# A change to a kernel

A Trainium2 kernel in raw Bass. Each change is traced through the code before it is run; then its result is given, and at the end why.

## The inputs

From the reference program:

~~~python
kernel_name = 'mk_audio_tower_d1_tok_audfeat256_r4_b0be01'
~~~

The reference program's inputs, by name, type and shape:

~~~text
x: float32 [8, 750, 64]
L0_tok_W_in: float32 [2, 64, 64]
L0_tok_b_in: float32 [2, 64]
L0_tok_W_out: float32 [2, 64, 64]
L0_tok_b_out: float32 [2, 64]
L0_tok_core_diag: float32 [64]
L0_tok_conv_filter: float32 [15]
L0_attn_Wq: float32 [64, 64]
L0_attn_Wk: float32 [64, 64]
L0_attn_Wv: float32 [64, 64]
L0_attn_Wo: float32 [64, 64]
L0_ffn_gate_w: float32 [64, 16]
L0_ffn_gate_b: float32 [16]
L0_ffn_w1: float32 [16, 64, 128]
L0_ffn_b1: float32 [16, 128]
L0_ffn_w2: float32 [16, 128, 64]
L0_ffn_b2: float32 [16, 64]
L0_ffn_gamma: float32 [64]
L0_ffn_beta: float32 [64]
~~~

## The kernel

This version passes the check below. Parts that the changes do not touch are left out, as marked.

~~~python
from contextlib import ExitStack
import concourse.bass as bass
from concourse import mybir
F32 = mybir.dt.float32
F32R = mybir.dt.float32r
I32 = mybir.dt.int32
ALU = mybir.AluOpType
ACT = mybir.ActivationFunctionType
AX = mybir.AxisListType
# ... lines 10 to 20 stand in the diff
EPS = 1e-5
class Signal:
    def __init__(self, sem, per, unit=1):
        self.sem, self.per, self.unit = sem, per, unit
    def after(self, g, k):
        return (self.per * g + k) * self.unit
def audio_tower(nc, x, w_in, b_in, w_out, b_out, core, filt, wq, wk, wv, wo,
                gate_w, gate_b, w1, b1, w2, b2, gamma, beta, out):
    B, T, D = x.shape
    TO = out.shape[1]
    E, _, F = w1.shape
    NG = B // PAIR
    NT = T // TOK
# ... lines 34 to 40 stand in the diff
    with ctx:
        def sb(name, shape, dt=F32):
            return ctx.enter_context(nc.sbuf_tensor(name, shape, dt))
        def bank(name):
            return ctx.enter_context(nc.psum_tensor(name, [P, 512], F32))
        def sem(name):
            return ctx.enter_context(nc.semaphore(name))
        def signal(name, per=1, unit=1):
            return Signal(sem(name), per, unit)
        ident = sb("ident", [P, P])
# ... lines 51 to 63 left out
        wo_s = sb("wo_s", [D, D])
        wo_t = sb("wo_t", [D, D])
        w_qk = sb("w_qk", [P, P])
        w_vo = sb("w_vo", [P, P])
        minus_half = sb("minus_half", [TOK, NJ])
        causal_cap = sb("causal_cap", [TOK, TOK])
        row_pos = sb("row_pos", [TOK, NR], I32)
        row_cnt = sb("row_cnt", [TOK, NR])
# ... lines 72 to 86 stand in the diff
        b2_mean = sb("b2_mean", [NJ * E, 1])
        b2_cent = sb("b2_cent", [NJ * E, D])
# ... lines 89 to 95 left out
        xn1 = [sb(f"xn1_{i}", [TOK, NJ, D]) for i in range(NG)]
        def by_tile(buf):
            return buf[0:TOK, :].rearrange("p (c n) -> p c n", c=NT)
        xn1_t = sb("xn1_t", [P, TO])
        q_t = sb("q_t", [P, TO])
        v_s = sb("v_s", [TOK, NR, P])
# ... lines 102 to 121 stand in the diff
        h2_beta = sb("h2_beta", [TOK, NJ, D])
        y_out = sb("y_out", [TOK, NJ, D])
        cent = {k: sb(f"cent_{k}", [TOK, NJ, D]) for k in "TAF"}
        csq = {k: sb(f"csq_{k}", [TOK, NJ, D]) for k in "TAF"}
        stat = {k: sb(f"stat_{k}", [TOK, 3, NJ]) for k in "TAF"}
        z = [[bank("z00"), bank("z01")], [bank("z10"), bank("z11")]]
        y = [bank("y0"), bank("y1")]
        a0, a1 = bank("a0"), bank("a1")
# ... lines 130 to 136 left out
        ld_turn = sem("ld_turn")
        ld_b2 = sem("ld_b2")
        ld_last = sem("ld_last")
        ld_filt = sem("ld_filt")
# ... lines 141 to 150 stand in the diff
        turned = sem("turned")
        turned_ready = sem("turned_ready")
# ... lines 153 to 158 left out
        small = sem("small")
        w1_ready = sem("w1_ready")
# ... lines 161 to 174 left out
        hres_ready = signal("hres_ready")
# ... lines 176 to 178 left out
        ln_rstd = {k: signal(f"ln_rstd_{k}") for k in "TAF"}
        ln_done = {k: signal(f"ln_done_{k}") for k in "TAF"}
# ... lines 181 to 184 left out
        v_ready = signal("v_ready")
        logit_done = signal("logit_done", PAIR)
# ... lines 187 to 195 stand in the diff
        gates_made = signal("gates_made")
# ... lines 197 to 209 stand in the diff
        h2_beta_ready = signal("h2_beta_ready")
# ... lines 211 to 223 stand in the diff
                ("T", 2, 1), ("T", 3, 0), ("T", 1, 4), ("S", 0, 6), ("A", 0, 0), ("T", 2, 2), ("T", 3, 1),
# ... lines 225 to 240 stand in the diff
        def walk(stages):
            for kind, g, s in plan:
                if kind in stages:
                    stages[kind](g, s)
        block = ctx.enter_context(nc.Block())
        halves = [slice(0, HT), slice(HT, T)]
# ... lines 247 to 253 left out
        def _(sp):
            def load_x(g):
                for b in range(PAIR):
                    src = x[PAIR * g + b].rearrange("(c p) d -> p c d", p=TOK)
                    sp.dma_start(x_in[g % 2][:, :, b, :], src).then_inc(x_in_ready[g], 16)
# ... lines 259 to 275 stand in the diff
                    view = y_out[:].rearrange("p (r b) d -> p r b d", b=PAIR)
                    for b in range(PAIR):
                        dst = out[PAIR * g + b].rearrange("(r p) d -> p r d", p=TOK)
                        sp.dma_start(dst, view[:, :, b, :]).then_inc(stored.sem, 16)
            load_x(0)
            load_x(1)
            sp.wait_ge(zeroed, 1)
            for b in range(PAIR):
# ... lines 284 to 300 stand in the diff
            sp.wait_ge(stored.sem, stored.after(NG - 1, PAIR))
        @block.scalar
        def _(act):
# ... lines 304 to 307 left out
            for rows, v in ((vec_rows[0:2], b_in), (vec_rows[2:4], b_out), (vec_rows[4:5], core.unsqueeze(0))):
                n = v.shape[0]
                act.dma_start(rows, v.unsqueeze(1).broadcast_to([n, PAIR, D])).then_inc(ld_vec, 16)
            act.dma_start(bias_last[:], b_out[0].unsqueeze(0).partition_broadcast(TOK).broadcast_to([TOK, PAIR, D]))\
                .then_inc(ld_bias, 16)
            def square(k, g):
                act.wait_ge(ln_cent[k].sem, ln_cent[k].after(g, 1))
                act.activation(csq[k][:], cent[k][:], ACT.Square).then_inc(ln_sq[k].sem, 1)
            def setup(_, s):
                if s == 0:
# ... lines 318 to 326 stand in the diff
                    done, dst, said = {1: (mm1, buf_b_g, tanh1), 2: (mm2, buf_a_g, tanh2), 3: (mm3, buf_a_g, tanh3)}[s]
                    bias = vec_cols[:, (0, 1, 3)[s - 1]:(0, 1, 3)[s - 1] + 1]
                    for h in range(2):
                        act.wait_ge(done.sem, done.after(g, h + 1))
                        act.activation(dst[:, halves[h]], banks[h][:, 0:HT], ACT.Tanh,
                                       bias=bias).then_inc(said.sem, 1)
# ... lines 333 to 344 left out
            def stage_a(g, s):
# ... lines 346 to 348 left out
                elif s == 1:
                    act.wait_ge(qv_done.sem, qv_done.after(g, 1))
                    act.copy(q_t[:], a0[:, 0:TO]).then_inc(qt_ready.sem, 1)
                    act.wait_ge(qv_done.sem, qv_done.after(g, 2))
                    act.copy(v_s[:].rearrange("p r n -> p (r n)"), a1[0:TOK, 0:NR * P]).then_inc(v_ready.sem, 1)
                elif s in (2, 3):
                    b = s - 2
                    act.wait_ge(logit_done.sem, logit_done.after(g, b + 1))
                    act.activation(attn[:, b, TOK:TO], a0[0:TOK, TOK:TO], ACT.Relu).then_inc(off_ready.sem, 1)
                    act.wait_ge(diag_ready.sem, diag_ready.after(g, NR * b + 1))
                    act.activation(attn[:, b, TO + TOK:TO + 2 * TOK], a1[0:TOK, TOK:2 * TOK],
                                   ACT.Relu).then_inc(off_ready.sem, 1)
# ... lines 361 to 369 stand in the diff
                elif s == 12:
                    act.wait_ge(gates_turned.sem, gates_turned.after(g, 1))
                    if g:
                        act.wait_ge(gates_out.sem, gates_out.after(g - 1, NR))
                    act.copy(gates_t[:], a1[0:NJ * E, 0:TOK]).then_inc(gates_t_ready.sem, 1)
            def stage_f(g, s):
                if s == 0:
                    act.wait_ge(y_added.sem, y_added.after(g, E))
                    act.copy(y_t[:], y[g % 2][:, 0:TO]).then_inc(yt_ready.sem, 1)
# ... lines 379 to 394 stand in the diff
            made = [0]
            def chain(ins):
                made[0] += 1
                ins.then_inc(pool_chain, 1)
# ... lines 399 to 401 left out
            nc.gpsimd.affine_select(out=ident[:], in_=ident[:], compare_op=ALU.not_equal, fill=1.0, base=0,
                                    pattern=[[-1, P]], channel_multiplier=1).then_inc(const_pool, 1)
            nc.gpsimd.memset(filt_row[:], 0.0).then_inc(zeroed, 1)
            pool.wait_ge(zeroed, 2)
            pool.dma_start(filt_row[0:1, MID:MID + TAPS], filt.unsqueeze(0)).then_inc(ld_filt, 16)
            nc.gpsimd.memset(w_qk[:], 0.0).then_inc(zeroed, 1)
            nc.gpsimd.memset(w_vo[:], 0.0).then_inc(zeroed, 1)
            chain(nc.gpsimd.memset(causal_cap[:], BIG))
            nc.gpsimd.affine_select(out=causal_cap[:], in_=causal_cap[:], compare_op=ALU.is_ge, fill=0.0, base=0,
                                    pattern=[[1, TOK]], channel_multiplier=-1).then_inc(const_pool, 1)
            pool.wait_ge(ld_filt, 16)
            pool.dma_start(filt_pad[:], filt_row[:]).then_inc(ld_filt, 16)
# ... lines 414 to 421 stand in the diff
            for b in range(PAIR):
                chain(nc.gpsimd.memset(centring[b * D:(b + 1) * D, b * D:(b + 1) * D], -1.0 / D))
            nc.gpsimd.tensor_tensor(centring[:], centring[:], ident[:], ALU.add).then_inc(centring_ready, 1)
            pool.wait_ge(ld_filt, 32)
# ... lines 426 to 440 stand in the diff
                                        ALU.pow).then_inc(ln_rstd[k].sem, 1)
            def stage_t(g, s):
                if s == 7:
                    inverse_root("T", g)
            def stage_a(g, s):
                if s == 6:
                    inverse_root("A", g)
            def stage_f(g, s):
                if s == 0:
                    if g == 0:
                        pool.wait_ge(ld_last, 32)
                    pool.wait_ge(ln_cent["A"].sem, ln_cent["A"].after(g, 1))
                    if g:
                        pool.wait_ge(y_out_ready.sem, y_out_ready.after(g - 1, 1))
                    nc.gpsimd.tensor_tensor(h2_beta[:], h2[g % 3][:], beta_b[:].broadcast_to([TOK, NJ, D]),
# ... lines 456 to 472 stand in the diff
                def __init__(self, sig):
                    self.sig, self.k, self.g = sig, 0, None
                def at(self, g):
# ... lines 476 to 479 left out
                def __call__(self, ins):
                    self.k += 1
                    ins.then_inc(self.sig.sem, 1)
# ... lines 483 to 486 left out
            def center(k, g, src):
                link, st = chains[k].at(g), stat[k]
# ... lines 489 to 492 left out
            def variance(k, g):
                link, st = chains[k].at(g), stat[k]
# ... lines 495 to 498 left out
            def normalise(k, g, dst):
                dve.wait_ge(ln_rstd[k].sem, ln_rstd[k].after(g, 1))
                nc.vector.tensor_tensor(dst[:], cent[k][:], wide(stat[k][:, 2, :]), ALU.mult).then_inc(ln_done[k].sem, 1)
            def setup(_, s):
                if s == 8:
                    dve.wait_ge(vec_turned, 2)
                    dve.wait_ge(ld_out, 32)
                    nc.vector.scalar_tensor_tensor(out=core_abs[:], in0=vec_cols[:, 4:5], scalar=-1.0, in1=vec_cols[:, 4:5],
                                                   op0=ALU.mult, op1=ALU.max).then_inc(core_ready, 1)
                    dve.wait_ge(core_ready, 1)
                    nc.vector.tensor_scalar(w_tok[:, 3, :], w_tok[:, 3, :], core_abs[:, 0:1], None,
                                            ALU.mult).then_inc(core_ready, 1)
# ... lines 511 to 517 stand in the diff
                    for b in range(PAIR):
                        r = slice(b * D, (b + 1) * D)
                        nc.vector.tensor_copy(w_qk[r, r], a1[r, 0:D]).then_inc(prod_ready, 1)
                        nc.vector.tensor_copy(w_vo[r, r], a1[r, 128:128 + D]).then_inc(prod_ready, 1)
                elif s == 3:
                    dve.wait_ge(const_pool, 1)
                    nc.vector.tensor_reduce(own_tile[:], ident[0:NJ * E, 0:NJ * E].rearrange("p (j e) -> p j e", j=NJ),
                                            AX.X, ALU.add).then_inc(b2_diag_ready, 1)
                elif s == 4:
                    dve.wait_ge(b2_diag_ready, 1)
                    dve.wait_ge(b2_rows, 1)
                    rows = a0[0:NJ * E, 256:256 + D]
# ... lines 530 to 535 left out
                    nc.vector.tensor_tensor(b2_diag[:], b2_cent[:].unsqueeze(1).broadcast_to([NJ * E, NJ, D]),
                                            own_tile[:].unsqueeze(2).broadcast_to([NJ * E, NJ, D]),
                                            ALU.mult).then_inc(b2_diag_ready, 1)
# ... lines 539 to 541 left out
                        nc.vector.tensor_copy(conv_w[:, k, :], conv_block(k)).then_inc(conv_w_ready, 1)
                elif s == 6:
# ... lines 544 to 557 stand in the diff
                        dve.wait_ge(x_turned.sem, x_turned.after(g, h + 1))
                        nc.vector.tensor_copy(buf_a[g][:, halves[h]], banks_of(g)[h][:, 0:HT]).then_inc(xt_ready.sem, 1)
                elif s == 2:
                    for h in range(2):
                        dve.wait_ge(tanh2.sem, tanh2.after(g, h + 1))
                        nc.vector.tensor_tensor(buf_b[g][:, halves[h]], buf_a[g][:, halves[h]], buf_a[g][:, halves[h]],
                                                ALU.mult).then_inc(squared.sem, 1)
                elif s == 4:
# ... lines 566 to 568 left out
                    for h in range(2):
                        dve.wait_ge(mm4.sem, mm4.after(g, h + 1))
                        sums = banks_of(g)[h][0:TOK, 0:NR * P].rearrange("p (c n) -> p c n", c=NR)
# ... lines 572 to 580 left out
            def pick_a(link, values, best):
                link(nc.vector.tensor_reduce(best, values, AX.X, ALU.max))
                link(nc.vector.tensor_tensor(work[:, 0], values, wide(best, E), ALU.is_equal))
            def pick_b(link, chosen):
                link(nc.vector.tensor_tensor(work[:, 1], work[:, 0], prio[:].broadcast_to([TOK, NJ, E]), ALU.mult))
                link(nc.vector.tensor_reduce(top[:, 4, :], work[:, 1], AX.X, ALU.max))
                link(nc.vector.tensor_tensor(chosen, work[:, 1], wide(top[:, 4, :], E), ALU.is_equal))
# ... lines 588 to 593 stand in the diff
                    for o, src in ((TO, a1[0:TOK, 0:TOK]), (0, a0[0:TOK, 0:TOK]),
                                   (TO + 2 * TOK, a0[0:TOK, TO:TO + TOK])):
                        if o == 0:
                            dve.wait_ge(off_ready.sem, off_ready.after(g, 2 * b + 1))
                        nc.vector.scalar_tensor_tensor(out=attn[:, b, o:o + TOK], in0=src, scalar=0.0,
                                                       in1=causal_cap[:], op0=ALU.max,
                                                       op1=ALU.min).then_inc(diag_ready.sem, 1)
                elif s == 4:
                    dve.wait_ge(ctx_done.sem, ctx_done.after(g, 1))
                    for r in range(NR):
                        js = slice(PAIR * r, PAIR * (r + 1))
                        ins = nc.vector.scalar_tensor_tensor(
                            out=h2[g % 3][:, js, :].rearrange("p j d -> p (j d)"), in0=a0[0:TOK, r * P:(r + 1) * P],
                            scalar=row_inv[:, r:r + 1], in1=hres[g][:, js, :].rearrange("p j d -> p (j d)"),
                            op0=ALU.mult, op1=ALU.add)
                    link(ins)
                elif s == 5:
                    center("A", g, h2[g % 3])
# ... lines 612 to 631 stand in the diff
                    pick_b(link, pick2[:])
                elif s == 11:
                    dve.wait_ge(exp_ready.sem, exp_ready.after(g, 1))
                    link(nc.vector.tensor_scalar(top[:, 5, :], top[:, 3, :], 1.0, None, ALU.add))
                    link(nc.vector.reciprocal(top[:, 6, :], top[:, 5, :]))
# ... lines 637 to 639 left out
                    nc.vector.tensor_tensor(gates[:], work[:, 0], work[:, 1], ALU.add).then_inc(gates_made.sem, 1)
# ... lines 641 to 644 left out
            def stage_f(g, s):
                link = chains["F"].at(g)
                if s == 2:
                    dve.wait_ge(y_turned.sem, y_turned.after(g, 1))
                    nc.vector.tensor_tensor(cent["F"][:].rearrange("p j d -> p (j d)"), y[g % 2][0:TOK, 0:NJ * D],
                                            y_base[g % 2][:].rearrange("p j d -> p (j d)"),
                                            ALU.add).then_inc(ln_cent["F"].sem, 1)
                elif s == 3:
                    variance("F", g)
                elif s == 4:
                    if g == 0:
                        dve.wait_ge(ld_last, 32)
                    dve.wait_ge(ln_cent["F"].sem, ln_cent["F"].after(g, 1))
                    link(nc.vector.tensor_tensor(scaled[:], cent["F"][:], gamma_b[:].broadcast_to([TOK, NJ, D]), ALU.mult))
                    dve.wait_ge(ln_rstd["F"].sem, ln_rstd["F"].after(g, 1))
                    link(nc.vector.tensor_tensor(yn[:], scaled[:], wide(stat["F"][:, 2, :]), ALU.mult))
                    dve.wait_ge(h2_beta_ready.sem, h2_beta_ready.after(g, 1))
                    if g:
                        dve.wait_ge(stored.sem, stored.after(g - 1, PAIR))
# ... lines 664 to 677 stand in the diff
            mm = nc.tensor.matmul
            pe.wait_ge(const_pool, 1)
            def setup(_, s):
                if s == 8:
                    pe.wait_ge(ld_vec, 48)
# ... lines 683 to 693 stand in the diff
                    mm(a1[:, 128:128 + D], wv2[:].rearrange("p b d -> p (b d)"), wo_t[:],
                       start=True, stop=True).then_inc(prod_done, 1)
                elif s == 4:
                    pe.wait_ge(ld_b2, 16)
                    pe.wait_ge(const_pool, 8)
                    mm(a0[0:NJ * E, 256:256 + D], rep6[:].rearrange("p j e -> p (j e)"), b2_s[:],
                       start=True, stop=True).then_inc(b2_rows, 1)
            def stage_t(g, s):
                banks = banks_of(g)
                if s == 0:
                    pe.wait_ge(x_in_ready[g], 16 * PAIR)
                    if g == 3:
                        pe.wait_ge(hres_ready.sem, hres_ready.after(0, 1))
                    for c in range(NT):
                        ins = nc.tensor.transpose(banks[c // NR][:, c % NR * TOK:(c % NR + 1) * TOK],
# ... lines 709 to 711 left out
                elif s in (1, 2, 3):
# ... lines 713 to 716 left out
                    src, ready, said = {1: (buf_a, xt_ready, mm1), 2: (buf_b, tanh1, mm2), 3: (buf_b, squared, mm3)}[s]
# ... lines 718 to 721 left out
                elif s == 4:
                    for c in range(NT):
                        if c % NR == 0:
                            pe.wait_ge(tanh3.sem, tanh3.after(g, c // NR + 1))
                        ins = mm(banks[c // NR][0:TOK, c % NR * P:(c % NR + 1) * P],
# ... lines 727 to 729 left out
                elif s == 5:
# ... lines 731 to 733 left out
                    for r in range(NR):
                        cs = [c for c in range(2 * r - 1, 2 * r + 3) if 0 <= c < NT]
                        for c in cs:
                            ins = mm(banks[0][0:TOK, r * P:(r + 1) * P], conv_w[:, c - 2 * r + 1, :],
                                     by_tile(buf_a[g])[:, c, :], start=c == cs[0], stop=c == cs[-1])
                    ins.then_inc(conv_done.sem, 1)
            def stage_a(g, s):
                if s == 0:
                    pe.wait_ge(ln_done["T"].sem, ln_done["T"].after(g, 1))
# ... lines 743 to 746 left out
                    for r in range(NR):
                        ins = nc.tensor.transpose(a0[:, r * TOK:(r + 1) * TOK],
# ... lines 749 to 751 left out
                elif s == 1:
# ... lines 753 to 758 left out
                    for r in range(NR):
                        ins = mm(a1[0:TOK, r * P:(r + 1) * P], xn1_t[:, r * TOK:(r + 1) * TOK], w_vo[:],
                                 start=True, stop=True)
                    ins.then_inc(qv_done.sem, 1)
                elif s in (2, 3):
# ... lines 764 to 771 left out
                    for m, dst in ((0, a0[0:TOK, 0:TO]), (1, a1[0:TOK, 0:2 * TOK]), (2, a0[0:TOK, TO:TO + TOK])):
                        ins = mm(dst, xn1_t[f, m * TOK:(m + 1) * TOK], q_t[f, m * TOK:TO], start=True, stop=True)
                    ins.then_inc(logit_done.sem, 1)
                elif s == 4:
                    pe.wait_ge(off_ready.sem, off_ready.after(g, 2 * PAIR))
                    pe.wait_ge(diag_ready.sem, diag_ready.after(g, NR * PAIR))
                    at = [0, TO, TO + 2 * TOK]
                    for r in range(NR):
                        for b in range(PAIR):
                            for m in range(r + 1):
                                ins = mm(a0[0:TOK, r * P + b * D:r * P + (b + 1) * D],
                                         attn[:, b, at[m] + (r - m) * TOK:at[m] + (r - m + 1) * TOK],
# ... lines 784 to 805 stand in the diff
                    nc.tensor.transpose(a1[0:NJ * E, 0:TOK], gates[:].rearrange("p j e -> p (j e)"),
                                        ident[0:TOK, 0:TOK]).then_inc(gates_turned.sem, 1)
                elif s == 13:
                    pe.wait_ge(gates_t_ready.sem, gates_t_ready.after(g, 1))
                    mm(a0[0:TOK, 0:NJ * D], gates_t[:], b2_diag[:].rearrange("p j d -> p (j d)"),
                       start=True, stop=True).then_inc(b2_done.sem, 1)
            def stage_f(g, s):
                if s == 1:
# ... lines 814 to 816 left out
                    for r in range(NR):
                        ins = mm(y[g % 2][0:TOK, r * P:(r + 1) * P], y_t[:, r * TOK:(r + 1) * TOK], centring[:],
# ... lines 819 to 839 stand in the diff
                    pe.wait_ge(ln_cent["F"].sem, ln_cent["F"].after(g - 2, 1))
                for b in range(PAIR):
                    ins = mm(y[g % 2][b * D:(b + 1) * D, 0:TO], w2_s[:, e, :], hid[:, (E * g + e) % HID, b],
                             start=e == 0, stop=e == E - 1)
                ins.then_inc(y_added.sem, 1)
# ... lines 845 to 848 left out
_OUT = ((8, 375, 64), "float32")
def kernel(**inputs):
# ... lines 851 to 856 left out
    for name in _INS:
        a = _np.ascontiguousarray(inputs[name])
        arrays[f"in_{name}_dram"] = a
        args.append(nc.dram_tensor(f"in_{name}_dram", a.shape, _mybir.dt.from_np(a.dtype), kind="ExternalInput").ap())
    args.append(nc.dram_tensor("out_dram", _OUT[0], _mybir.dt.from_np(_np.dtype(_OUT[1])), kind="ExternalOutput").ap())
# ... lines 862 to 864 left out
~~~

## The check

Each version is built for the chip and then run in the instruction-level simulator with its race detector on. The run must end, and the outputs must be finite and agree with the reference within bounds. A version can fail by a data race, a semaphore race, a deadlock, NaN or inf, wrong values, a read of memory that it has not written, or a refusal by the build. The simulator fills memory that was never written with NaN and refuses most reads of bytes that still belong to an earlier tile.

## Change 1, to the kernel above

~~~diff
--- before.py
+++ after.py
@@ -10,11 +10,10 @@
 P = 128
 TOK = 125
 PAIR = 2
-GATE_LAG = 3
-OUT_LAG = 5
-REL = 5
+GATE_LEAD = 2
+OUT_LAG = 2
+XG = 4
 HID = 3
-EARLY = 4
 CHUNKS = [0, 1, 2, 4, 6, 8, 10, 12, 14]
 ROW = 768
 BIG = 3.4028234663852886e38
@@ -34,7 +33,7 @@
     NR = TO // TOK
     NJ = NR * PAIR
     HT = T // 2
-    W = TO + 1
+    DX = D - 1
     TAPS = filt.shape[0]
     assert D * PAIR == P and F == P and T == 2 * TO and HT == NR * TOK
     ctx = ExitStack()
@@ -72,15 +71,11 @@
         row_inv = sb("row_inv", [TOK, NR])
         prio_i = sb("prio_i", [TOK, E], I32)
         prio = sb("prio", [TOK, 1, E])
-        gate_raw = sb("gate_raw", [P, E])
-        gate_s = sb("gate_s", [P, 2, E], F32R)
-        gate_bb = sb("gate_bb", [TOK, 1, E])
-        w1_raw = sb("w1_raw", [P, E, F])
-        w1_hi = sb("w1_hi", [P, E, F], F32R)
-        w1_lo = sb("w1_lo", [P, E, F], F32R)
+        gate_s = sb("gate_s", [P, PAIR, E])
+        gate_last = sb("gate_last", [P, PAIR, E])
+        w1_s = sb("w1_s", [P, E, F])
+        w1_last = sb("w1_last", [P, E, F])
         w2_s = sb("w2_s", [F, E, D])
-        b1_s = sb("b1_s", [E, F])
-        b1_col = sb("b1_col", [F, E])
         b2_s = sb("b2_s", [E, D])
         rep6 = sb("rep6", [E, NJ, E])
         own_tile = sb("own_tile", [NJ * E, NJ])
@@ -102,20 +97,19 @@
         attn = sb("attn", [TOK, PAIR, NJ * TOK])
         h2 = [sb(f"h2_{i}", [TOK, NJ, D]) for i in range(3)]
         xn2 = sb("xn2", [TOK, NJ, D])
-        split = sb("split", [TOK, NJ, 2, D], F32R)
-        xs = [sb(f"xs{i}", [P, PAIR, W], F32R) for i in range(2)]
-        logits = sb("logits", [TOK, NJ, E])
+        xa = sb("xa", [TOK, NJ, D])
+        xa_t = [sb(f"xa_t{i}", [P, TO]) for i in range(2)]
         top = sb("top", [TOK, 8, NJ])
         pick1 = sb("pick1", [TOK, NJ, E])
         pick2 = sb("pick2", [TOK, NJ, E])
-        work = sb("work", [TOK, 4, NJ, E])
+        work = sb("work", [TOK, 3, NJ, E])
         gates = sb("gates", [TOK, NJ, E])
         gates_t = sb("gates_t", [NJ * E, TOK])
         y_base = [sb(f"y_base{i}", [TOK, NJ, D]) for i in range(2)]
-        gates_dram = nc.dram_tensor("gates_dram", [NG, E, PAIR, TO], F32)
-        gate_all = sb("gate_all", [P, E, PAIR, TO])
+        gates_dram = nc.dram_tensor("gates_dram", [NG, PAIR, E, TO], F32)
+        gate_all = sb("gate_all", [P, E, TO])
+        xg = sb("xg", [P, XG, TO])
         hid = sb("hid", [F, HID, PAIR, TO])
-        rel = sb("rel", [F, REL, PAIR, TO])
         y_t = sb("y_t", [P, TO])
         scaled = sb("scaled", [TOK, NJ, D])
         yn = sb("yn", [TOK, NJ, D])
@@ -141,10 +135,10 @@
         ld_band = sem("ld_band")
         ld_attn = sem("ld_attn")
         ld_gate = sem("ld_gate")
-        ld_gate_b = sem("ld_gate_b")
         ld_w1 = sem("ld_w1")
         ld_w2 = sem("ld_w2")
         zeroed = sem("zeroed")
+        blanked = sem("blanked")
         const_pool = sem("const_pool")
         pool_chain = sem("pool_chain")
         core_ready = sem("core_ready")
@@ -187,9 +181,9 @@
         off_ready = signal("off_ready", 2 * PAIR)
         diag_ready = signal("diag_ready", NR * PAIR)
         ctx_done = signal("ctx_done")
-        split_ready = signal("split_ready")
-        split_turned = signal("split_turned", PAIR)
-        xs_ready = signal("xs_ready", PAIR)
+        xa_ready = signal("xa_ready")
+        xa_turned = signal("xa_turned")
+        xat_ready = signal("xat_ready")
         gate_done = signal("gate_done")
         diff_ready = signal("diff_ready")
         exp_ready = signal("exp_ready")
@@ -197,13 +191,12 @@
         gates_turned = signal("gates_turned")
         gates_t_ready = signal("gates_t_ready")
         gates_out = signal("gates_out", NR, 16)
-        gate_all_ready = [signal(f"gate_all_ready{k}", 1, 16) for k in range(len(CHUNKS))]
+        gate_all_ready = [signal(f"gate_all_ready{k}", PAIR, 16) for k in range(len(CHUNKS))]
         b2_done = signal("b2_done")
         y_base_ready = signal("y_base_ready")
         z_done = signal("z_done", PAIR * E)
-        hid0_ready = signal("hid0_ready", E)
-        rel_ready = signal("rel_ready", PAIR * E)
-        hid1_ready = signal("hid1_ready", E)
+        xg_ready = signal("xg_ready", E)
+        hid_ready = signal("hid_ready", PAIR * E)
         y_added = signal("y_added", E)
         yt_ready = signal("yt_ready")
         y_turned = signal("y_turned")
@@ -211,13 +204,13 @@
         y_out_ready = signal("y_out_ready")
         stored = signal("stored", PAIR, 16)
         t_chain = signal("t_chain", 2)
-        a_chain = signal("a_chain", 22)
+        a_chain = signal("a_chain", 19)
         f_chain = signal("f_chain", 3)
-        beside = {0: [("A", 1, 3)], 1: [("T", 3, 6), ("A", 1, 4), ("T", 3, 7)], 2: [("A", 1, 5)],
-                  3: [("A", 1, 6), ("T", 3, 8), ("F", -1, 0)], 4: [("A", 1, 7)], 5: [],
-                  6: [("F", -1, 1), ("A", 1, 8), ("F", -1, 2)], 7: [("A", 1, 9)], 8: [], 9: [("A", 1, 10)],
-                  10: [], 11: [("F", -1, 3), ("A", 1, 11)], 12: [("F", -1, 4)], 13: [("A", 1, 12)],
-                  14: [("A", 1, 13), ("A", 2, 0), ("F", -1, 5)], 15: [("A", 2, 1), ("A", 2, 2)]}
+        beside = {0: [("A", 1, 3)], 1: [("T", 3, 7), ("A", 1, 4)], 2: [("A", 1, 5), ("T", 3, 8)],
+                  3: [("A", 1, 6), ("F", -1, 0)], 4: [("A", 1, 7)], 5: [("A", 1, 8), ("F", -1, 1)],
+                  6: [("A", 1, 9), ("F", -1, 2)], 7: [("A", 1, 10)], 8: [("A", 1, 11)], 9: [("A", 1, 12)],
+                  10: [("A", 1, 13), ("F", -1, 3)], 11: [("F", -1, 4)], 12: [("A", 2, 0)],
+                  13: [("A", 2, 1), ("F", -1, 5)], 14: [("A", 2, 2)], 15: []}
         plan = [("T", 0, 0), ("T", 1, 0), ("S", 0, 0), ("T", 0, 1), ("S", 0, 8), ("S", 0, 5), ("T", 0, 2),
                 ("T", 1, 1), ("T", 0, 3), ("T", 0, 4), ("S", 0, 1), ("T", 1, 2), ("S", 0, 2), ("S", 0, 3),
                 ("T", 2, 0), ("T", 0, 5), ("T", 0, 6), ("T", 0, 7), ("S", 0, 4), ("T", 1, 3), ("T", 0, 8),
@@ -225,16 +218,16 @@
                 ("A", 0, 1), ("T", 1, 5), ("A", 0, 2), ("T", 2, 3), ("A", 0, 3), ("S", 0, 7), ("T", 3, 2),
                 ("A", 0, 4), ("T", 2, 4), ("A", 0, 5), ("T", 1, 6), ("T", 3, 3), ("A", 0, 6), ("T", 2, 5),
                 ("T", 1, 7), ("A", 0, 7), ("T", 3, 4), ("T", 1, 8), ("A", 0, 8), ("A", 0, 9), ("T", 3, 5),
-                ("in", 0, 0), ("A", 0, 10), ("A", 0, 11), ("in", 0, 1), ("in", 0, 2), ("A", 0, 12), ("T", 2, 6),
-                ("A", 0, 13), ("T", 2, 7), ("A", 1, 0), ("A", 1, 1), ("in", 0, 3), ("T", 2, 8), ("A", 1, 2)]
+                ("A", 0, 10), ("A", 0, 11), ("A", 0, 12), ("T", 2, 6),
+                ("A", 0, 13), ("T", 2, 7), ("A", 1, 0), ("A", 1, 1), ("T", 2, 8), ("T", 3, 6), ("A", 1, 2)]
+        plan += [("gate", 0, e) for e in range(GATE_LEAD)]
         for n in range(NG * E + OUT_LAG):
             g, e = n // E, n % E
-            if EARLY <= n < NG * E:
+            if n + GATE_LEAD < NG * E:
+                plan.append(("gate", (n + GATE_LEAD) // E, (n + GATE_LEAD) % E))
+            if n < NG * E:
                 plan.append(("in", g, e))
-            if 0 <= n - GATE_LAG < NG * E:
-                plan.append(("gate", (n - GATE_LAG) // E, (n - GATE_LAG) % E))
-            if n < NG * E:
-                plan += [(k, g + d, s) for k, d, s in beside[e] if 0 <= g + d < NG]
+                plan += [(k, g + d, s) for k, d, s in beside[e] if 0 <= g + d < NG and (k != "T" or g == 0)]
             if n >= OUT_LAG:
                 plan.append(("out", (n - OUT_LAG) // E, (n - OUT_LAG) % E))
         plan += [("F", NG - 1, s) for s in range(6)]
@@ -259,17 +252,17 @@
             def stage_a(g, s):
                 if s == 12:
                     sp.wait_ge(gates_t_ready.sem, gates_t_ready.after(g, 1))
-                    rows = gates_dram[g].rearrange("e b (r p) -> r b e p", r=NR)
+                    rows = gates_dram[g].rearrange("b e (r p) -> r b e p", r=NR)
                     for r in range(NR):
                         sp.dma_start(rows[r], gates_t[r * PAIR * E:(r + 1) * PAIR * E, :]).then_inc(gates_out.sem, 16)
                     sp.wait_ge(gates_out.sem, gates_out.after(g, NR))
                     for k, (e0, e1) in enumerate(zip(CHUNKS, CHUNKS[1:] + [E])):
                         if g:
-                            sp.wait_ge(hid0_ready.sem, hid0_ready.after(g - 1, e1))
-                            sp.wait_ge(hid1_ready.sem, hid1_ready.after(g - 1, e1))
-                        src = gates_dram[g, e0:e1].rearrange("e b t -> (e b t)")
-                        sp.dma_start(gate_all[:, e0:e1].rearrange("p e b t -> p (e b t)"),
-                                     src.partition_broadcast(P)).then_inc(gate_all_ready[k].sem, 16)
+                            sp.wait_ge(xg_ready.sem, xg_ready.after(g - 1, e1))
+                        for b in range(PAIR):
+                            sp.dma_start(gate_all[b * D:(b + 1) * D, e0:e1, :],
+                                         gates_dram[g, b, e0:e1].partition_broadcast(D))\
+                                .then_inc(gate_all_ready[k].sem, 16)
             def stage_f(g, s):
                 if s == 5:
                     sp.wait_ge(y_out_ready.sem, y_out_ready.after(g, 1))
@@ -284,17 +277,21 @@
                 sp.dma_start(w_tok[b * D:(b + 1) * D, 2:4, b * D:(b + 1) * D],
                              w_out.rearrange("n d m -> d n m")).then_inc(ld_out, 16)
             sp.dma_start(wo_s[:], wo).then_inc(ld_turn, 16)
-            sp.dma_start(b1_s[:], b1).then_inc(ld_turn, 16)
             sp.dma_start(wq2[:], wq.unsqueeze(1).broadcast_to([D, PAIR, D])).then_inc(ld_attn, 16)
             sp.dma_start(wv2[:], wv.unsqueeze(1).broadcast_to([D, PAIR, D])).then_inc(ld_attn, 16)
             sp.dma_start(wk_s[:], wk).then_inc(ld_attn, 16)
             sp.dma_start(w2_s[:], w2.rearrange("e f h -> f e h")).then_inc(ld_w2, 16)
             sp.wait_ge(x_turned.sem, x_turned.after(0, 2))
             load_x(2)
+            sp.wait_ge(blanked, 3)
             for b in range(PAIR):
-                sp.dma_start(w1_raw[b * D:(b + 1) * D, :, :], w1.rearrange("e h f -> h e f")).then_inc(ld_w1, 16)
-            for b in range(PAIR):
-                sp.dma_start(gate_raw[b * D:(b + 1) * D, :], gate_w).then_inc(ld_gate, 16)
+                at, last = slice(b * D, b * D + DX), slice(b * D + DX, (b + 1) * D)
+                sp.dma_start(gate_s[at, b, :], gate_w[0:DX]).then_inc(ld_gate, 16)
+                sp.dma_start(gate_s[last, b, :], gate_b.unsqueeze(0)).then_inc(ld_gate, 16)
+                sp.dma_start(gate_last[at, b, :], gate_w[DX].partition_broadcast(DX)).then_inc(ld_gate, 16)
+                sp.dma_start(w1_s[at], w1[:, 0:DX, :].rearrange("e h f -> h e f")).then_inc(ld_w1, 16)
+                sp.dma_start(w1_s[last], b1.unsqueeze(0)).then_inc(ld_w1, 16)
+                sp.dma_start(w1_last[at], w1[:, DX, :].partition_broadcast(DX)).then_inc(ld_w1, 16)
             sp.wait_ge(x_turned.sem, x_turned.after(1, 2))
             load_x(3)
             walk({"A": stage_a, "F": stage_f})
@@ -318,9 +315,6 @@
                     act.wait_ge(vec_turned, 1)
                     act.copy(vec_cols[:], a1[:, 0:5]).then_inc(vec_turned, 1)
                     act.wait_ge(vec_turned, 2)
-                elif s == 7:
-                    act.wait_ge(ld_w1, 32)
-                    act.copy(w1_hi[:], w1_raw[:]).then_inc(w1_ready, 1)
             def stage_t(g, s):
                 banks, buf_a_g, buf_b_g = banks_of(g), buf_a[g], buf_b[g]
                 if s in (1, 2, 3):
@@ -361,9 +355,8 @@
                 elif s == 5:
                     square("A", g)
                 elif s == 8:
-                    for b in range(PAIR):
-                        act.wait_ge(split_turned.sem, split_turned.after(g, b + 1))
-                        act.copy(xs[g % 2][:, b, 0:TO], (a0, a1)[b][:, 0:TO]).then_inc(xs_ready.sem, 1)
+                    act.wait_ge(xa_turned.sem, xa_turned.after(g, 1))
+                    act.copy(xa_t[g % 2][:], a0[:, 0:TO]).then_inc(xat_ready.sem, 1)
                 elif s == 10:
                     act.wait_ge(diff_ready.sem, diff_ready.after(g, 1))
                     act.activation(top[:, 3, :], top[:, 2, :], ACT.Exp).then_inc(exp_ready.sem, 1)
@@ -379,16 +372,12 @@
                 elif s == 2:
                     square("F", g)
             def expert(g, e):
-                if g == 0 and e == 0:
-                    act.wait_ge(turned_ready, 2)
                 n = E * g + e
+                if n >= HID:
+                    act.wait_ge(y_added.sem, n - HID + 1)
                 for b in range(PAIR):
                     act.wait_ge(z_done.sem, z_done.after(g, PAIR * e + b + 1))
-                    if n >= REL:
-                        gated = (hid0_ready, hid1_ready)[b]
-                        act.wait_ge(gated.sem, n - REL + 1)
-                    act.activation(rel[:, n % REL, b], z[e % 2][b][:, 0:TO], ACT.Relu,
-                                   bias=b1_col[:, e:e + 1]).then_inc(rel_ready.sem, 1)
+                    act.activation(hid[:, n % HID, b], z[e % 2][b][:, 0:TO], ACT.Relu).then_inc(hid_ready.sem, 1)
             walk({"S": setup, "T": stage_t, "A": stage_a, "F": stage_f, "in": expert})
         @block.gpsimd
         def _(pool):
@@ -414,8 +403,10 @@
             nc.gpsimd.iota(row_pos[:], pattern=[[TOK, NR]], base=0, channel_multiplier=1).then_inc(const_pool, 1)
             nc.gpsimd.iota(prio_i[:], pattern=[[-1, E]], base=E, channel_multiplier=0).then_inc(const_pool, 1)
             nc.gpsimd.memset(minus_half[:], -0.5).then_inc(const_pool, 1)
-            for buf in xs:
-                nc.gpsimd.memset(buf[:, :, TO:W].bitcast(F32), 0.0).then_inc(const_pool, 1)
+            nc.gpsimd.memset(gate_s[:], 0.0).then_inc(blanked, 1)
+            nc.gpsimd.memset(gate_last[:], 0.0).then_inc(blanked, 1)
+            nc.gpsimd.memset(w1_last[:], 0.0).then_inc(blanked, 1)
+            nc.gpsimd.memset(xa[:], 1.0).then_inc(const_pool, 1)
             pool.wait_ge(const_pool, 1)
             nc.gpsimd.tensor_copy(rep6[:], ident[0:E, 0:E].unsqueeze(1).broadcast_to([E, NJ, E])).then_inc(const_pool, 1)
             chain(nc.gpsimd.memset(centring[:], 0.0))
@@ -426,15 +417,13 @@
             shifts = bass.AP(filt_pad, 0, [[1, TOK], [1, BANDW]])
             pool.dma_start(band[:, 0:BANDW], shifts).then_inc(ld_band, 16)
             pool.dma_start(b2_s[:], b2).then_inc(ld_b2, 16)
-            pool.dma_start(gate_bb[:, 0, :], gate_b.partition_broadcast(TOK)).then_inc(ld_gate_b, 16)
             pool.dma_start(gamma_b[:, 0, :], gamma.partition_broadcast(TOK)).then_inc(ld_last, 16)
             pool.dma_start(beta_b[:, 0, :], beta.partition_broadcast(TOK)).then_inc(ld_last, 16)
-            pool.wait_ge(const_pool, 5)
+            pool.wait_ge(const_pool, 4)
             def setup(_, s):
                 if s == 7:
-                    pool.wait_ge(w1_ready, 1)
-                    nc.gpsimd.tensor_tensor(w1_lo[:], w1_raw[:], w1_hi[:].bitcast(F32),
-                                            ALU.subtract).then_inc(w1_ready, 1)
+                    pool.wait_ge(ld_w1, 16 * 3 * PAIR)
+                    nc.gpsimd.tensor_tensor(w1_s[:], w1_s[:], w1_last[:], ALU.subtract).then_inc(w1_ready, 1)
             def inverse_root(k, g):
                 pool.wait_ge(ln_var[k].sem, ln_var[k].after(g, 1))
                 nc.gpsimd.tensor_tensor(stat[k][:, 2, :], stat[k][:, 1, :], minus_half[:],
@@ -456,17 +445,7 @@
                                             ALU.add).then_inc(h2_beta_ready.sem, 1)
                 elif s == 3:
                     inverse_root("F", g)
-            def gate(g, e):
-                n = E * g + e
-                pool.wait_ge(rel_ready.sem, rel_ready.after(g, PAIR * e + 2))
-                if e in CHUNKS:
-                    k = CHUNKS.index(e)
-                    pool.wait_ge(gate_all_ready[k].sem, gate_all_ready[k].after(g, 1))
-                if n >= HID:
-                    pool.wait_ge(y_added.sem, n - HID + 1)
-                nc.gpsimd.tensor_tensor(hid[:, n % HID, 1], rel[:, n % REL, 1], gate_all[:, e, 1],
-                                        ALU.mult).then_inc(hid1_ready.sem, 1)
-            walk({"S": setup, "T": stage_t, "A": stage_a, "F": stage_f, "gate": gate})
+            walk({"S": setup, "T": stage_t, "A": stage_a, "F": stage_f})
         @block.vector
         def _(dve):
             class Chain:
@@ -511,7 +490,6 @@
                 elif s == 1:
                     dve.wait_ge(turned, 1)
                     nc.vector.tensor_copy(wo_t[:], a0[0:D, 0:D]).then_inc(turned_ready, 1)
-                    nc.vector.tensor_copy(b1_col[:], a0[:, 128:128 + E]).then_inc(turned_ready, 1)
                 elif s == 2:
                     dve.wait_ge(zeroed, 4)
                     dve.wait_ge(prod_done, 1)
@@ -544,14 +522,11 @@
                     dve.wait_ge(const_pool, 4)
                     nc.vector.tensor_scalar(row_cnt[:], row_pos[:], 1.0, None, ALU.max).then_inc(small, 1)
                     nc.vector.tensor_copy(prio[:, 0, :], prio_i[:]).then_inc(small, 1)
-                    dve.wait_ge(ld_gate_b, 16)
-                    dve.wait_ge(ld_gate, 32)
-                    nc.vector.tensor_copy(gate_s[:, 0, :], gate_raw[:]).then_inc(small, 1)
+                    dve.wait_ge(ld_gate, 16 * 3 * PAIR)
+                    nc.vector.tensor_tensor(gate_s[:], gate_s[:], gate_last[:], ALU.subtract).then_inc(small, 1)
                     dve.wait_ge(small, 3)
                     nc.vector.reciprocal(row_inv[:], row_cnt[:]).then_inc(small, 1)
-                    nc.vector.tensor_tensor(gate_s[:, 1, :], gate_raw[:], gate_s[:, 0, :].bitcast(F32),
-                                            ALU.subtract).then_inc(small, 1)
-                    dve.wait_ge(small, 5)
+                    dve.wait_ge(small, 4)
             def stage_t(g, s):
                 if s == 0:
                     for h in range(2):
@@ -588,6 +563,7 @@
             def stage_a(g, s):
                 link = chains["A"].at(g)
                 first, second = top[:, 0, :], top[:, 1, :]
+                logits = a1[0:TOK, 0:NJ * E].rearrange("p (j e) -> p j e", e=E)
                 if s in (2, 3):
                     b = s - 2
                     dve.wait_ge(logit_done.sem, logit_done.after(g, b + 1))
@@ -612,20 +588,19 @@
                 elif s == 6:
                     variance("A", g)
                 elif s == 7:
+                    if g == 0:
+                        dve.wait_ge(const_pool, 5)
+                    dve.wait_ge(ln_rstd["A"].sem, ln_rstd["A"].after(g, 1))
+                    nc.vector.tensor_tensor(xa[:, :, 0:DX], cent["A"][:, :, 0:DX],
+                                            stat["A"][:, 2, :].unsqueeze(2).broadcast_to([TOK, NJ, DX]),
+                                            ALU.mult).then_inc(xa_ready.sem, 1)
                     normalise("A", g, xn2)
-                    dve.wait_ge(ln_done["A"].sem, ln_done["A"].after(g, 1))
-                    link(nc.vector.tensor_copy(split[:, :, 0, :], xn2[:]))
-                    nc.vector.tensor_tensor(split[:, :, 1, :], xn2[:], split[:, :, 0, :].bitcast(F32),
-                                            ALU.subtract).then_inc(split_ready.sem, 1)
                 elif s == 9:
                     dve.wait_ge(gate_done.sem, gate_done.after(g, 1))
-                    sums = a0[0:TOK, 0:NJ * 2 * E].rearrange("p (j s e) -> p j s e", s=2, e=E)
-                    link(nc.vector.tensor_tensor(work[:, 3], sums[:, :, 1, :], gate_bb[:].broadcast_to([TOK, NJ, E]), ALU.add))
-                    link(nc.vector.tensor_tensor(logits[:], sums[:, :, 0, :], work[:, 3], ALU.add))
-                    pick_a(link, logits[:], first)
+                    pick_a(link, logits, first)
                     pick_b(link, pick1[:])
                 elif s == 10:
-                    link(nc.vector.scalar_tensor_tensor(out=work[:, 2], in0=pick1[:], scalar=-BIG, in1=logits[:],
+                    link(nc.vector.scalar_tensor_tensor(out=work[:, 2], in0=pick1[:], scalar=-BIG, in1=logits,
                                                         op0=ALU.mult, op1=ALU.add))
                     pick_a(link, work[:, 2], second)
                     nc.vector.tensor_tensor(top[:, 2, :], second, first, ALU.subtract).then_inc(diff_ready.sem, 1)
@@ -664,14 +639,14 @@
                     nc.vector.tensor_tensor(y_out[:], yn[:], h2_beta[:], ALU.add).then_inc(y_out_ready.sem, 1)
             def gate(g, e):
                 n = E * g + e
-                dve.wait_ge(rel_ready.sem, rel_ready.after(g, PAIR * e + 1))
                 if e in CHUNKS:
                     k = CHUNKS.index(e)
-                    dve.wait_ge(gate_all_ready[k].sem, gate_all_ready[k].after(g, 1))
-                if n >= HID:
-                    dve.wait_ge(y_added.sem, n - HID + 1)
-                nc.vector.tensor_tensor(hid[:, n % HID, 0], rel[:, n % REL, 0], gate_all[:, e, 0],
-                                        ALU.mult).then_inc(hid0_ready.sem, 1)
+                    dve.wait_ge(gate_all_ready[k].sem, gate_all_ready[k].after(g, PAIR))
+                if e == 0:
+                    dve.wait_ge(xat_ready.sem, xat_ready.after(g, 1))
+                if n >= XG:
+                    dve.wait_ge(z_done.sem, PAIR * (n - XG + 1))
+                nc.vector.tensor_tensor(xg[:, n % XG], xa_t[g % 2][:], gate_all[:, e], ALU.mult).then_inc(xg_ready.sem, 1)
             walk({"S": setup, "T": stage_t, "A": stage_a, "F": stage_f, "gate": gate})
         @block.tensor
         def _(pe):
@@ -683,11 +658,10 @@
                     nc.tensor.transpose(a1[:, 0:5], vec_rows[:].rearrange("n b d -> n (b d)"), ident[0:5, 0:5])\
                         .then_inc(vec_turned, 1)
                 elif s == 1:
-                    pe.wait_ge(ld_turn, 32)
-                    nc.tensor.transpose(a0[0:D, 0:D], wo_s[:], ident[0:D, 0:D])
-                    nc.tensor.transpose(a0[:, 128:128 + E], b1_s[:], ident[0:E, 0:E]).then_inc(turned, 1)
+                    pe.wait_ge(ld_turn, 16)
+                    nc.tensor.transpose(a0[0:D, 0:D], wo_s[:], ident[0:D, 0:D]).then_inc(turned, 1)
                 elif s == 2:
-                    pe.wait_ge(turned_ready, 2)
+                    pe.wait_ge(turned_ready, 1)
                     pe.wait_ge(vec_turned, 2)
                     pe.wait_ge(ld_attn, 48)
                     mm(a1[:, 0:D], wq2[:].rearrange("p b d -> p (b d)"), wk_s[:], start=True, stop=True)
@@ -784,22 +758,19 @@
                                          v_s[:, m, b * D:(b + 1) * D], start=m == 0, stop=m == r)
                     ins.then_inc(ctx_done.sem, 1)
                 elif s == 8:
-                    pe.wait_ge(split_ready.sem, split_ready.after(g, 1))
-                    for b in range(PAIR):
-                        for r in range(NR):
-                            ins = nc.tensor.transpose(
-                                (a0, a1)[b][:, r * TOK:(r + 1) * TOK],
-                                split[:, PAIR * r + b].rearrange("p s d -> p (s d)").bitcast(F32),
-                                ident[0:TOK, 0:TOK])
-                        ins.then_inc(split_turned.sem, 1)
+                    pe.wait_ge(xa_ready.sem, xa_ready.after(g, 1))
+                    for r in range(NR):
+                        ins = nc.tensor.transpose(a0[:, r * TOK:(r + 1) * TOK],
+                                                  xa[:, PAIR * r:PAIR * (r + 1)].rearrange("p b d -> p (b d)"),
+                                                  ident[0:TOK, 0:TOK])
+                    ins.then_inc(xa_turned.sem, 1)
                 elif s == 9:
                     if g == 0:
-                        pe.wait_ge(small, 5)
-                    pe.wait_ge(xs_ready.sem, xs_ready.after(g, PAIR))
-                    for j in range(NJ):
-                        r, b = j // PAIR, j % PAIR
-                        ins = mm(a0[0:TOK, j * 2 * E:(j + 1) * 2 * E], xs[g % 2][:, b, r * TOK:(r + 1) * TOK],
-                                 gate_s[:].rearrange("p s e -> p (s e)"), start=True, stop=True)
+                        pe.wait_ge(small, 4)
+                    pe.wait_ge(xat_ready.sem, xat_ready.after(g, 1))
+                    for r in range(NR):
+                        ins = mm(a1[0:TOK, r * PAIR * E:(r + 1) * PAIR * E], xa_t[g % 2][:, r * TOK:(r + 1) * TOK],
+                                 gate_s[:].rearrange("p b e -> p (b e)"), start=True, stop=True)
                     ins.then_inc(gate_done.sem, 1)
                 elif s == 12:
                     pe.wait_ge(gates_made.sem, gates_made.after(g, 1))
@@ -819,21 +790,20 @@
                                  start=True, stop=True)
                     ins.then_inc(y_turned.sem, 1)
             def expert_in(g, e):
-                if e == 0:
-                    pe.wait_ge(xs_ready.sem, xs_ready.after(g, PAIR))
-                    if g == 0:
-                        pe.wait_ge(w1_ready, 2)
-                        pe.wait_ge(hres_ready.sem, hres_ready.after(1, 1))
-                if g == 0 and e == 1:
+                n = E * g + e
+                if n == 0:
+                    pe.wait_ge(w1_ready, 1)
+                    pe.wait_ge(hres_ready.sem, hres_ready.after(1, 1))
+                if n == 1:
                     pe.wait_ge(hres_ready.sem, hres_ready.after(NG - 1, 1))
+                if n >= 2:
+                    pe.wait_ge(hid_ready.sem, PAIR * (n - 1))
+                pe.wait_ge(xg_ready.sem, n + 1)
                 for b in range(PAIR):
-                    if g or e >= 2:
-                        pe.wait_ge(rel_ready.sem, rel_ready.after(g, PAIR * (e - 2) + b + 1))
-                    mm(z[e % 2][b][:, 0:W], w1_hi[:, e, :], xs[g % 2][:, b, :], start=True, stop=False)
-                    mm(z[e % 2][b][:, 0:W], w1_lo[:, e, :], xs[g % 2][:, b, :], start=False, stop=True).then_inc(z_done.sem, 1)
+                    f = slice(b * D, (b + 1) * D)
+                    mm(z[e % 2][b][:, 0:TO], w1_s[f, e, :], xg[f, n % XG], start=True, stop=True).then_inc(z_done.sem, 1)
             def expert_out(g, e):
-                pe.wait_ge(hid0_ready.sem, hid0_ready.after(g, e + 1))
-                pe.wait_ge(hid1_ready.sem, hid1_ready.after(g, e + 1))
+                pe.wait_ge(hid_ready.sem, hid_ready.after(g, PAIR * (e + 1)))
                 if g == 0 and e == 0:
                     pe.wait_ge(ld_w2, 16)
                 if g >= 2 and e == 0:
~~~

### Trace

1. The diff, in order.
 - Constants: `GATE_LEAD`, `OUT_LAG` 2, `XG` 4; `DX = D - 1` replaces `W`.
 - Buffers: `gate_s`, `gate_last`, `w1_s`, `w1_last`, `xa`, `xa_t`, `xg` replace the hi/lo splits, `xs`, `rel`, `logits`. `work` shrinks to 3 planes, and `gate_all` and `gates_dram` are re-laid.
 - Semaphores: `blanked`, `xa_*`, `xat_ready`, `xg_ready`, `hid_ready`; `a_chain` 22 to 19.
 - Plan: `beside`, gate before in, T 3 stages.
 - SP: gate broadcast by half, augmented weight loads behind `blanked` 3.
 - ACT: `w1_hi` and the `b1_col` bias are gone; expert writes `hid`.
 - Pool: the two `xs` memsets on `const_pool` go, three `blanked` memsets and one `xa` memset come; final wait 5 to 4; `w1_s` subtract; gate job removed.
 - DVE: gate on x, `small` total 4, logits in PSUM `a1`, `xa` at stage 7 behind `const_pool` 5.
 - PE: one transpose in setup 1, `turned_ready` 1, plain fp32 matmuls.

2. Algebra. Does dropping the last feature keep the logits? `cent` sums to zero over D, so x[63] = -sum of the others. Weights become w[h] - w[63], and the row at `last` holds the bias against a 1.0 in `xa`. `w1_last` and `gate_last` are memset to 0, so the bias rows subtract 0. For relu(g·(wx+b)) to equal g·relu(wx+b), g must be non-negative, as a softmax gate is. This holds up to rounding.

3. Weight loads. `ld_gate` gets 3 DMAs × 2 halves × 16 = 96, and `ld_w1` the same. The waits are `16 * 3 * PAIR` = 96. The memsets precede through `sp.wait_ge(blanked, 3)`. `w1_s` needs no memset: rows 0..62, 63, 64..126 and 127 are all written. Closed.

4. `small`: row_cnt 1, prio 2, gate_s 3, row_inv 4. DVE waits 3 then 4, and PE waits 4. Consistent.

5. `a_chain`: links removed are the split copy, `work[:, 3]` and `logits`, three in all. 22 - 3 = 19 matches.

6. The xg ring. At n=4 DVE waits `z_done` ≥ 2·(4-4+1) = 2, so expert 0's two matmuls are over before slot 0 is rewritten. PE at n=0 waits `xg_ready` 1. At the last, n=63, PE waits 64, and DVE waits `z_done` 120, which is experts 0..59, with slot 3 last read by 59. Does the plan supply it? gate 63 is issued at n=61 before in 61, and needs in 59. Closed.

7. z banks and hid. At n=2 PE waits `hid_ready` 2, so expert 0's pair has been drained from z[0]. At n=3 ACT waits `y_added` 1 before reusing hid slot 0; out 0 sits at n=2 in the plan, before in 3. Closed.

8. `xa_t[0]` is rewritten for g=2. ACT's copy waits `xa_turned`, which follows `xa_ready` from DVE; DVE issued that after all of g=0's gate multiplies, and the Trainium skill gives VectorE a strict FIFO queue. The copy also overwrites what PE's gate matmul of g=0 read; DVE passed `gate_done` of g=0 long before. Closed. For `gate_all`, SP waits `xg_ready.after(g - 1, e1)`, and each chunk collects 2·16 = 32, which DVE waits for.

9. `const_pool` has changed producers, so the increments are counted. Before: ident 1, causal_cap 2, row_pos 3, prio_i 4, minus_half 5, two `xs` memsets 6 and 7, rep6 8. This agrees with the unchanged PE line `pe.wait_ge(const_pool, 8)`, which guards the read of `rep6` and so needs the rep6 increment to be number 8. Now: ident 1, causal_cap 2, row_pos 3, prio_i 4, minus_half 5, `xa` 6, rep6 7.

10. Does an eighth increment exist elsewhere? The three blanking memsets go to `blanked`, not `const_pool`. Left-out lines 399 to 401 stand before ident; an increment there would let `const_pool` 1 pass before ident was ready and would have made rep6 number 9 in the passing code, unprotected by the wait for 8. For the wait for 8 the same holds of another engine's increment that can land before `rep6`'s. The added `+` lines hold only the one `xa` increment. So the total likely stays 7.

11. Who waits for 8? PE setup stage 4, `pe.wait_ge(const_pool, 8)` before the `b2_rows` matmul. `("S", 0, 4)` is still in `plan`, after T 0 7, so PE reaches it. The semaphore stops at 7 and PE never goes on. DVE's stage 4 then sits on `dve.wait_ge(b2_rows, 1)`, and ACT, Pool and SP run dry behind them; SP's last wait on `stored` is never met.

12. Are the other lowered waits faults met sooner? Pool's `wait_ge(const_pool, 4)` is one short of minus_half at 5. However, the `chain` increments of the centring memsets come after it in Pool's order, and Pool waits on `pool_chain` for them, so its read in T 0 7 is covered. DVE's wait for 5 is one short of `xa` at 6. That use is at A 0 7, beyond S 0 4 in the plan, so DVE stops first; and `ln_rstd["A"]` from Pool, issued after the `xa` memset, would order it anyway.

13. PSUM logits in `a1`: matmul output columns 0..95 in 125 rows, read by DVE under `gate_done`. The next writer, the gates transpose, waits `gates_made`, which is after the reads. Legal: each reading op has one PSUM tensor.

14. Weighing: arithmetic, rings and bank reuse close. The count of `const_pool` does not: 7 increments against a wait for 8, on every schedule and early in the setup. The forecast is a run that stops with PE waiting at setup stage 4 and the other engines behind it.

Verdict before the run: it deadlocks (chance of passing: 4 in 100).

### Result

The version deadlocked.

~~~text
DeadlockException: Deadlock detected!
simulate(): machine quiescent with 55 timeline(s) still parked — deadlock:
  core 0 I-1493: parked on SemWait { wait: SyncWait { sync_type: semaphore, id: 116, ant_name: Some("const_pool"), wait_mode: sem_ge_imm, wait_value: Some(8), wait_reg: None }, receive_overhead_ns: 29 }
  core 0 I-256: parked on SemWait { wait: SyncWait { sync_type: semaphore, id: 140, ant_name: Some("mm3"), wait_mode: sem_ge_imm, wait_value: Some(3), wait_reg: None }, receive_overhead_ns: 8 }
[cut]
~~~

## Trying a fix

Step 11 finds it: the message's wait for `const_pool` at 8 is PE's in setup stage 4, against step 9's seven increments; `mm3` at 3 is ACT waiting behind it at T 1 3. The repair needs 7 there, and steps 12's waits need 5 and 6.

~~~diff
--- before.py
+++ after.py
@@ -420,5 +420,5 @@
             pool.dma_start(gamma_b[:, 0, :], gamma.partition_broadcast(TOK)).then_inc(ld_last, 16)
             pool.dma_start(beta_b[:, 0, :], beta.partition_broadcast(TOK)).then_inc(ld_last, 16)
-            pool.wait_ge(const_pool, 4)
+            pool.wait_ge(const_pool, 5)
             def setup(_, s):
                 if s == 7:
@@ -590,5 +590,5 @@
                 elif s == 7:
                     if g == 0:
-                        dve.wait_ge(const_pool, 5)
+                        dve.wait_ge(const_pool, 6)
                     dve.wait_ge(ln_rstd["A"].sem, ln_rstd["A"].after(g, 1))
                     nc.vector.tensor_tensor(xa[:, :, 0:DX], cent["A"][:, :, 0:DX],
@@ -670,5 +670,5 @@
                 elif s == 4:
                     pe.wait_ge(ld_b2, 16)
-                    pe.wait_ge(const_pool, 8)
+                    pe.wait_ge(const_pool, 7)
                     mm(a0[0:NJ * E, 256:256 + D], rep6[:].rearrange("p j e -> p (j e)"), b2_s[:],
                        start=True, stop=True).then_inc(b2_rows, 1)
~~~

With `rep6` as increment 7, the PE wait can be met and still covers the copy that it guards. The waits for 5 and 6 now cover `minus_half` and `xa`, and Pool issues both increments before its own wait, so neither can block. No buffer or increment is added. What remains is a fault later in the rings, in left-out lines or in the rounding of the folded weights, none of which the stopped run reached. Chance of passing: 84 in 100.

The patched version passed the check.

The run confirms that the patched version finishes and agrees with the reference in the simulator; it was not run on a chip. The wait for 7 cures the fault and gives up no part of the change. The raised waits for 5 and 6 were not tested alone: step 12 argues that Pool's order already covers both uses, so the text before the patch says too much where it says that these waits "need 5 and 6"; they only match each wait to its producer. No other printed `const_pool` wait needs mending.

## Why change 1 failed

The deciding rule comes from the code: a `wait_ge` for a count above the sum of all increments never passes. Before the change the two `xs` memsets brought the copy into `rep6` to number 8, so PE's wait both passed and guarded the read.

A chip would hang too (not run): the Trainium skill's page on debugging hangs lists unsatisfiable semaphore waits as a cause.

The trace in hindsight. The forecast was right, and steps 9 to 11 decided it: 8 - 2 + 1 = 7 increments against a wait for 8.

Step 10 reasons about left-out lines 399 to 401. The stop at a wait for 8 and the patched version's pass with a wait for 7 bear out its total.

Step 12 counts DVE's wait for 5 among the lowered waits, but the diff adds it; only Pool's was lowered. It argues that the two low waits are covered by Pool's order. The waits on `pool_chain` stand in left-out lines, so the printed code alone does not show that part of the argument. The failing version reported no race before its stop, but it never reached A 0 7, so the `xa` part remains unsettled. The patched version has neither low wait, since it waits for 5 and 6.

The closures on the xg ring, the z banks, hid and the logits in `a1` fit the pass of the patched version, which leaves those lines alone. The failing version stopped before the expert stages.

To carry over. When a change adds, removes or reorders increments on a semaphore that several instructions increment, renumber every increment in order and compare each wait, including waits on other engines outside the diff, with the number of the producer it guards.
